# Vector-engine block transposes through SBUF and PSUM, and a partition-shifted Scalar copy, added to the start-up phase of the fused Perceiver block

A Trainium2 kernel in raw Bass, reviewed for correctness before it was run.

## The reference

~~~python
import numpy as np
import jax
import jax.numpy as jnp
def _softmax(x, axis=-1):
    return jax.nn.softmax(x, axis=axis)
def _gelu(x):
    return jax.nn.gelu(x, approximate=True)
def _silu(x):
    return jax.nn.silu(x)
def _sigmoid(x):
    return jax.nn.sigmoid(x)
def _layernorm(x, axis=-1, eps=1e-05):
    m = jnp.mean(x, axis=axis, keepdims=True)
    v = jnp.var(x, axis=axis, keepdims=True)
    return (x - m) / jnp.sqrt(v + eps)
def _scatter_add(tgt, idx, src, axis=0):
    return tgt.at[idx].add(src)
def _segment_sum(src, seg, n):
    return jax.ops.segment_sum(src, seg, n)
kernel_name = 'mk_perceiver_d1_seqx_r2_a6c956'
def setup_inputs(seed: int=0):
    np.random.seed(seed)
    _w = jnp.asarray
    def _rec_inputs():
        import jax
        import jax.numpy as jnp
        _rk = jax.random.key(seed)
        x = 4.136e-05 + 0.9999 * jax.random.normal(jax.random.fold_in(_rk, 1), (8, 64, 512), jnp.float32)
        _lenS = 64 - jax.random.randint(jax.random.fold_in(_rk, 7), (8,), 0, max(1, 64 // 4) + 1, jnp.int32)
        _lenS2 = 1601 - jax.random.randint(jax.random.fold_in(_rk, 8), (8,), 0, max(1, 1601 // 4) + 1, jnp.int32)
        _ctx_1024P = jax.random.normal(jax.random.fold_in(_rk, 11), (8, 16, 512), jnp.float32)
        _ctx_1024c = jax.random.dirichlet(jax.random.fold_in(_rk, 511), 0.3 * jnp.ones((16,), jnp.float32), (8, 1601))
        _ctx_1024t = jnp.einsum('bsk,bkd->bsd', _ctx_1024c, _ctx_1024P)
        _ctx_1024t = _ctx_1024t * jax.lax.rsqrt(jnp.mean(jnp.square(_ctx_1024t)) + 1e-12) * 0.953939
        ctx_1024 = 7.22013e-05 + 1.00017 * (_ctx_1024t + 0.3 * jax.random.normal(jax.random.fold_in(_rk, 611), (8, 1601, 512), jnp.float32))
        return (x, ctx_1024)
    x, ctx_1024 = _rec_inputs()
    def _L0_xattn_setup():
        import jax, jax.numpy as jnp
        import numpy as np
        D_MODEL = 512
        N_HEADS = 16
        D_HEAD = D_MODEL // N_HEADS
        LN_EPS = 1e-05
        def layer_norm(x, gamma, beta):
            mu = jnp.mean(x, axis=-1, keepdims=True)
            var = jnp.mean(jnp.square(x - mu), axis=-1, keepdims=True)
            return (x - mu) * jax.lax.rsqrt(var + LN_EPS) * gamma + beta
        key = jax.random.key(seed)
        ks = jax.random.split(key, 8)
        B, T = (4, 1024)
        s = 1.0 / np.sqrt(D_MODEL)
        return {'encoder_seq': jax.random.normal(ks[0], (B, T, D_MODEL), jnp.float32), 'decoder_seq': jax.random.normal(ks[1], (B, T, D_MODEL), jnp.float32), 'Wq': jax.random.normal(ks[2], (D_MODEL, D_MODEL), jnp.float32) * s, 'bq': jnp.zeros((D_MODEL,), jnp.float32), 'Wk': jax.random.normal(ks[3], (D_MODEL, D_MODEL), jnp.float32) * s, 'bk': jnp.zeros((D_MODEL,), jnp.float32), 'Wv': jax.random.normal(ks[4], (D_MODEL, D_MODEL), jnp.float32) * s, 'bv': jnp.zeros((D_MODEL,), jnp.float32), 'ln_gamma': jnp.ones((D_MODEL,), jnp.float32), 'ln_beta': jnp.zeros((D_MODEL,), jnp.float32)}
    _L0_xattn_all = _L0_xattn_setup()
    _L0_xattn_in = {k: v for k, v in _L0_xattn_all.items() if k in ('Wq', 'bq', 'Wk', 'bk', 'Wv', 'bv', 'ln_gamma', 'ln_beta')}
    del _L0_xattn_all
    def _L0_attn_setup():
        import jax, jax.numpy as jnp
        import numpy as np
        import math
        T, N, D, H = (1024, 2, 512, 16)
        HD = D // H
        key = jax.random.key(seed)
        k1, k2, k3, k4, k5 = jax.random.split(key, 5)
        scale = 0.02
        return {'x': jax.random.normal(k1, (T, N, D), dtype=jnp.float32), 'q_weight': jax.random.normal(k2, (D, H, HD), dtype=jnp.float32) * scale, 'v_weight': jax.random.normal(k3, (D, H, HD), dtype=jnp.float32) * scale, 'out_w': jax.random.normal(k4, (D, D), dtype=jnp.float32) * scale, 'out_b': jax.random.normal(k5, (D,), dtype=jnp.float32) * scale}
    _L0_attn_all = _L0_attn_setup()
    _L0_attn_in = {k: v for k, v in _L0_attn_all.items() if k in ('q_weight', 'v_weight', 'out_w', 'out_b')}
    del _L0_attn_all
    def _L0_ffn_setup():
        import jax, jax.numpy as jnp
        import numpy as np
        B, N, DIM = (2, 1024, 512)
        HEADS, DIM_HEAD, EXPERTS = (8, 64, 8)
        SCALE = DIM_HEAD ** (-0.5)
        key = jax.random.key(seed)
        ks = jax.random.split(key, 6)
        dim_inner = HEADS * DIM_HEAD
        return {'x': jax.random.normal(ks[0], (B, N, DIM), jnp.float32), 'w_q': jax.random.normal(ks[1], (DIM, dim_inner), jnp.float32) * 0.02, 'w_k': jax.random.normal(ks[2], (DIM, dim_inner), jnp.float32) * 0.02, 'w_gate': jax.random.normal(ks[3], (DIM, HEADS * EXPERTS), jnp.float32) * 0.02, 'value_experts': jax.random.normal(ks[4], (EXPERTS, HEADS, DIM, DIM_HEAD), jnp.float32) * 0.02, 'output_experts': jax.random.normal(ks[5], (EXPERTS, HEADS, DIM_HEAD, DIM), jnp.float32) * 0.02}
    _L0_ffn_all = _L0_ffn_setup()
    _L0_ffn_in = {k: v for k, v in _L0_ffn_all.items() if k in ('w_q', 'w_k', 'w_gate', 'value_experts', 'output_experts')}
    del _L0_ffn_all
    return {'x': x, 'ctx_1024': ctx_1024, 'L0_xattn_Wq': _L0_xattn_in['Wq'], 'L0_xattn_bq': _L0_xattn_in['bq'], 'L0_xattn_Wk': _L0_xattn_in['Wk'], 'L0_xattn_bk': _L0_xattn_in['bk'], 'L0_xattn_Wv': _L0_xattn_in['Wv'], 'L0_xattn_bv': _L0_xattn_in['bv'], 'L0_xattn_ln_gamma': _L0_xattn_in['ln_gamma'], 'L0_xattn_ln_beta': _L0_xattn_in['ln_beta'], 'L0_attn_q_weight': _L0_attn_in['q_weight'], 'L0_attn_v_weight': _L0_attn_in['v_weight'], 'L0_attn_out_w': _L0_attn_in['out_w'], 'L0_attn_out_b': _L0_attn_in['out_b'], 'L0_ffn_w_q': _L0_ffn_in['w_q'], 'L0_ffn_w_k': _L0_ffn_in['w_k'], 'L0_ffn_w_gate': _L0_ffn_in['w_gate'], 'L0_ffn_value_experts': _L0_ffn_in['value_experts'], 'L0_ffn_output_experts': _L0_ffn_in['output_experts']}
def reference(x, ctx_1024, L0_xattn_Wq, L0_xattn_bq, L0_xattn_Wk, L0_xattn_bk, L0_xattn_Wv, L0_xattn_bv, L0_xattn_ln_gamma, L0_xattn_ln_beta, L0_attn_q_weight, L0_attn_v_weight, L0_attn_out_w, L0_attn_out_b, L0_ffn_w_q, L0_ffn_w_k, L0_ffn_w_gate, L0_ffn_value_experts, L0_ffn_output_experts):
    import jax
    import jax.numpy as jnp
    def _L0_xattn_ref(encoder_seq, decoder_seq, Wq, bq, Wk, bk, Wv, bv, ln_gamma, ln_beta):
        import jax, jax.numpy as jnp
        import numpy as np
        D_MODEL = 512
        N_HEADS = 16
        D_HEAD = D_MODEL // N_HEADS
        LN_EPS = 1e-05
        def layer_norm(x, gamma, beta):
            mu = jnp.mean(x, axis=-1, keepdims=True)
            var = jnp.mean(jnp.square(x - mu), axis=-1, keepdims=True)
            return (x - mu) * jax.lax.rsqrt(var + LN_EPS) * gamma + beta
        B, T_dec, _ = decoder_seq.shape
        T_enc = encoder_seq.shape[1]
        q = (decoder_seq @ Wq.T + bq).reshape(B, T_dec, N_HEADS, D_HEAD)
        k = (encoder_seq @ Wk.T + bk).reshape(B, T_enc, N_HEADS, D_HEAD)
        v = (encoder_seq @ Wv.T + bv).reshape(B, T_enc, N_HEADS, D_HEAD)
        scale = 1.0 / np.sqrt(D_HEAD)
        kv = jnp.einsum('bthd,bthe->bhde', k, v)
        att = jnp.einsum('bqhd,bhde->bqhe', q, kv) * scale
        att = att.reshape(B, T_dec, D_MODEL)
        return layer_norm(att + decoder_seq, ln_gamma, ln_beta)
    def _L0_attn_ref(x, q_weight, v_weight, out_w, out_b):
        import jax, jax.numpy as jnp
        import numpy as np
        import math
        T, N, D, H = (1024, 2, 512, 16)
        HD = D // H
        head_dim = q_weight.shape[-1]
        inv_sqrt_d = 1.0 / math.sqrt(head_dim)
        q = jnp.einsum('tbm,mhd->tbhd', x, q_weight)
        q_sq = jnp.einsum('tbhd,tbhd->tbh', q, q)
        squared_dist = q_sq[:, None] + q_sq[None, :] - 2.0 * jnp.einsum('tbhd,sbhd->tsbh', q, q)
        attn_logits = -squared_dist * inv_sqrt_d
        attn_weights = jax.nn.softmax(attn_logits, axis=1)
        A = jnp.einsum('mhd,nhd->hmn', q_weight, q_weight) * inv_sqrt_d
        XA = jnp.einsum('tbm,hmn->tbhn', x, A)
        PXA = jnp.einsum('tsbh,sbhm->tbhm', attn_weights, XA)
        PXAV = jnp.einsum('tbhm,mhd->tbhd', PXA, v_weight).reshape(x.shape[0], x.shape[1], -1)
        return PXAV @ out_w.T + out_b
    def _L0_ffn_ref(x, w_q, w_k, w_gate, value_experts, output_experts):
        import jax, jax.numpy as jnp
        import numpy as np
        B, N, DIM = (2, 1024, 512)
        HEADS, DIM_HEAD, EXPERTS = (8, 64, 8)
        SCALE = DIM_HEAD ** (-0.5)
        b, n, _ = x.shape
        q = (x @ w_q).reshape(b, n, HEADS, DIM_HEAD).transpose(0, 2, 1, 3)
        k = (x @ w_k).reshape(b, n, HEADS, DIM_HEAD).transpose(0, 2, 1, 3)
        gates = jax.nn.sigmoid((x @ w_gate).reshape(b, n, HEADS, EXPERTS).transpose(0, 2, 1, 3))
        sel = jnp.argmax(gates, axis=-1)
        gm = jax.nn.one_hot(sel, EXPERTS, dtype=x.dtype) * gates
        values = jnp.einsum('bhne,ehdk,bnd->bhnk', gm, value_experts, x)
        sim = jnp.einsum('bhid,bhjd->bhij', q * SCALE, k)
        causal_mask = jnp.triu(jnp.ones((n, n), dtype=bool), 1)
        sim = jnp.where(causal_mask, jnp.finfo(sim.dtype).min, sim)
        attn = jax.nn.softmax(sim, axis=-1)
        out = jnp.einsum('bhij,bhjk->bhik', attn, values)
        out = jnp.einsum('bhne,ehkd,bhnk->bhnd', gm, output_experts, out)
        return out.sum(axis=1)
    x = x + _L0_xattn_ref(ctx_1024, _layernorm(x, axis=-1), L0_xattn_Wq, L0_xattn_bq, L0_xattn_Wk, L0_xattn_bk, L0_xattn_Wv, L0_xattn_bv, L0_xattn_ln_gamma, L0_xattn_ln_beta)
    x = x + _L0_attn_ref(_layernorm(x, axis=-1), L0_attn_q_weight, L0_attn_v_weight, L0_attn_out_w, L0_attn_out_b)
    x = x + _L0_ffn_ref(_layernorm(x, axis=-1), L0_ffn_w_q, L0_ffn_w_k, L0_ffn_w_gate, L0_ffn_value_experts, L0_ffn_output_experts)
    return x
_drawn_inputs = setup_inputs
def setup_inputs(seed=0):
    import zlib
    import numpy as np
    out = dict(_drawn_inputs(seed))
    spreads = {'L0_xattn_bq': (0.0, 0.1),
     'L0_xattn_bk': (0.0, 0.1),
     'L0_xattn_bv': (0.0, 0.1),
     'L0_xattn_ln_gamma': (1.0, 0.2),
     'L0_xattn_ln_beta': (0.0, 0.1)}
    factors = {'L0_attn_q_weight': 8.0,
     'L0_attn_v_weight': 8.0,
     'L0_attn_out_w': 8.0,
     'L0_attn_out_b': 4.072,
     'L0_ffn_w_q': 8.0,
     'L0_ffn_w_k': 8.0,
     'L0_ffn_w_gate': 3.319,
     'L0_ffn_value_experts': 3.273,
     'L0_ffn_output_experts': 3.242}
    for name, (base, spread) in spreads.items():
        noise = np.random.default_rng([zlib.crc32(name.encode()), seed]).standard_normal(out[name].shape)
        drawn = base * np.exp(spread * noise) if base else spread * noise
        out[name] = jnp.asarray(drawn.astype(out[name].dtype))
    for name, factor in factors.items():
        out[name] = (out[name] * factor).astype(out[name].dtype)
    return out
~~~

## The kernel before

This version passed the check below.

Parts that the change does not touch are left out, as marked.

~~~python
from contextlib import ExitStack
from math import sqrt
import concourse.bass as bass
from concourse import mybir
F32 = mybir.dt.float32
F32R = mybir.dt.float32r
BF16 = mybir.dt.bfloat16
ALU = mybir.AluOpType
ACT = mybir.ActivationFunctionType
AX_X = mybir.AxisListType.X
P = 128
MASKED = -1e30
LN_EPS = 1e-5
def perceiver_block(nc, a, out):
    B, S, D = a["x"].shape
    T = a["ctx_1024"].shape[1]
    N = B * S
    KC = D // P
    NT = N // P
    ROWS = 4
    CH = T // (P * ROWS)
    REM = T - CH * P * ROWS
    NSLOT = CH * ROWS + 1
# ... lines 24 to 27 left out
    NE = 8
    NG = S // 16
    INV1 = 1.0 / sqrt(D1)
    SCALE2 = float(D2) ** -0.5
    NADD = NSLOT - 1
    SUMMED = [ROWS * c + ROWS - 1 for c in range(CH)] + [NADD]
    assert (N, D, KC, NT, CH, NG) == (512, 512, 4, 4, 3, 4) and 0 < REM < P
    with ExitStack() as ctx:
        def sb(name, shape, dt=F32):
            return ctx.enter_context(nc.sbuf_tensor(name, shape, dt))
        def sem(name):
            return ctx.enter_context(nc.semaphore(name))
# ... lines 40 to 47 left out
        wk = sb("wk", [P, KC, D])
        kv = sb("kv", [P, B, D])
        sx = sb("sx", [P, B, D])
        wvh = sb("wvh", [P, KC, D], F32R)
# ... lines 52 to 64 left out
        neghalf = sb("neghalf", [P, S])
        cb = sb("cb", [P, KC, P])
        scol = sb("scol", [P, KC, 4 * B])
        halves = sb("halves", [P, 48])
        hm4 = sb("hm4", [P, 4])
        which = sb("which", [P, 32])
        batch_of = sb("batch_of", [P, B])
        ones = sb("ones", [P, 1])
        blank = sb("blank", [P, D], BF16)
        expo = sb("expo", [P, NT])
        stats = sb("stats", [P, NT, 6])
        mv = sb("mv", [P, NT, 2])
        vareps = sb("vareps", [P, NT])
        rstd = sb("rstd", [P, NT])
        negmax = sb("negmax", [P, 2, H2])
        rz = sb("rz", [P, 2, H2])
        esum = sb("esum", [P, 2, H2])
        erec = sb("erec", [P, 2, H2])
        gamma, beta, out_b = par[:, 0, :], kv[:, B - 1, :], par[:, 2, :]
        cross = par
        g32f, ghf, glf = (t[:, :, :].rearrange("p k n -> p (k n)") for t in (g32, gh, gl))
        left, right, srow = raw[:, 12, :], raw[:, 11, :], raw[:, 10, :]
        row_terms = psum_tmp[:, :].rearrange("p (c j g q) -> p c j g q", c=KC, j=4, q=8)
        wv_again = raw[:, 4:8, :]
        wv_raw = sx[:, 4:8, :]
        z = sx[:, 0:4, :]
        tmp = raw[:, 9:11, :]
        wg_raw = raw[:, 8, :].rearrange("p (k n) -> p k n", n=P)
        wg_hi = hi[:, 8, :].rearrange("p (k n) -> p k n", n=P)
        wg_lo = lo[:, 8, :].rearrange("p (k n) -> p k n", n=P)
        sxf = sx[:, :, :].rearrange("p b d -> p (b d)")
        vv = sxf[:, 0:NG * H1 * (D1 + 1)].rearrange("p (g h d) -> p g h d", g=NG, h=H1)
        vals = sxf[:, 0:NT * D].rearrange("p (i h e) -> p i h e", i=NT, h=H2)
        gmT = sxf[0:H2 * NE, 3136:3136 + N]
        oT = xn
        gate_rep = [wk, g32]
        o_buf = [mb, qT]
        gm_rows = nc.dram_tensor("gm_rows", [H2 * NE, N], F32).ap()
        ering = sxf[:, 2112:2112 + 2 * D].rearrange("p (r n) -> p r n", r=2)
        gateT = sxf[:, 3136:3136 + N]
        gsc = raw[:, 11, :].rearrange("p (r n) -> p r n", r=2)
        gates = gsc[:, 0, :]
        gsel = gsc[:, 1, :]
        gm = sxf[:, 3648:3648 + NT * H2 * NE]
        tie = sb("tie", [P, NT * H2 * NE])
        gmax = sb("gmax", [P, NT * H2])
        ps = ctx.enter_context(nc.psum_tensor("ps", [P, 8, 512], F32))
        acc, mir = ps[:, 0:3, :], ps[:, 3:6, :]
        bank = [ps[:, n, :] for n in range(8)]
        ld_x, ld_qv, ld_wq, ld_wv, ld_wk, ld_par, ld_beta = (sem(s) for s in ("ld_x", "ld_qv", "ld_wq", "ld_wv", "ld_wk", "ld_par", "ld_beta"))
        ld_ctx = [sem(f"ld_ctx{c}") for c in range(CH + 1)]
        ld_first, ld_second = sem("ld_first"), sem("ld_second")
        first_hi, first_lo = sem("first_hi"), sem("first_lo")
        ld_bk, ld_bv, ld_wv2, ld_wg = (sem(s) for s in ("ld_bk", "ld_bv", "ld_wv2", "ld_wg"))
        ld_w = [sem("ld_w0"), sem("ld_w1")]
        consts, bfconst, blank_set = sem("consts"), sem("bfconst"), sem("blank_set")
        c_mm, c_done, ld_bq = sem("c_mm"), sem("c_done"), sem("ld_bq")
        s_stats, s_aggr, s_var, s_rstd, s_norm = (
            [sem(f"{s}{n}") for n in range(4)] for s in ("s_stats", "s_aggr", "s_var", "s_rstd", "s_norm"))
        xT_mm, xT_hi, xT_lo = sem("xT_mm"), sem("xT_hi"), sem("xT_lo")
        w_hi, w_lo, wq_low = sem("w_hi"), sem("w_lo"), sem("wq_low")
        q_mm, q_done = sem("q_mm"), sem("q_done")
        ctx_hi, ctx_lo, ctx_sum, sum_out = (sem(s) for s in ("ctx_hi", "ctx_lo", "ctx_sum", "sum_out"))
        gram_mm, cr_act, cr_dve, g_up, mir_mm, g_add, gt_mm, gh_done, gl_done = (
            sem(s) for s in ("gram_mm", "cr_act", "cr_dve", "g_up", "mir_mm", "g_add", "gt_mm", "gh_done", "gl_done"))
        m_mm, m_done, kv_mm, kv_done = (sem(s) for s in ("m_mm", "m_done", "kv_mm", "kv_done"))
        half_ones, s_mm, srow_done, sT_mm, s_done, r_mm, pick_done = (
            sem(s) for s in ("half_ones", "s_mm", "srow_done", "sT_mm", "s_done", "r_mm", "pick_done"))
        bk_near, rk_near, rv_sum, right_near, rb_done, r2_mm, r2_dve, r2_act = (
            sem(s) for s in ("bk_near", "rk_near", "rv_sum", "right_near", "rb_done", "r2_mm", "r2_dve", "r2_act"))
        att_mm, y_done, xb_done, z_done, x1_done, ob_done = (
            sem(s) for s in ("att_mm", "y_done", "xb_done", "z_done", "x1_done", "ob_done"))
        qq_done, vv_mm, vv_done, samepos_done = (sem(s) for s in ("qq_done", "vv_mm", "vv_done", "samepos_done"))
        d_mm, d_add, d_exp, sqb_mm, row_done, d_rec, nv_mm, nv_done, vv_ones = (
            sem(s) for s in ("d_mm", "d_add", "d_exp", "sqb_mm", "row_done", "d_rec", "nv_mm", "nv_done", "vv_ones"))
        lg_mm, mx_done, nm_done, e_done, eT_mm, eT_done = (
            sem(s) for s in ("lg_mm", "mx_done", "nm_done", "e_done", "eT_mm", "eT_done"))
        pT_mm, pT_hi, pT_lo, op_mm, x2_done = (sem(s) for s in ("pT_mm", "pT_hi", "pT_lo", "op_mm", "x2_done"))
        k_done, wg_hi_done, wg_lo_done, gl_mm, gT_done, gl2_mm, ge_done, g_step, gm_done = (
            sem(s) for s in ("k_done", "wg_hi_done", "wg_lo_done", "gl_mm", "gT_done", "gl2_mm", "ge_done", "g_step", "gm_done"))
        gmT_mm, gmT_done, gm_stored = (sem(s) for s in ("gmT_mm", "gmT_done", "gm_stored"))
        ld_rep = [sem("ld_rep0"), sem("ld_rep1")]
        v_zero, v_mm, v_gated, v_added = (sem(s) for s in ("v_zero", "v_mm", "v_gated", "v_added"))
        e_rec, e_scaled, num_mm, oT_done = (sem(s) for s in ("e_rec", "e_scaled", "num_mm", "oT_done"))
        o_mul, o_hi, o_lo, out_mm, fin, st_out = (sem(s) for s in ("o_mul", "o_hi", "o_lo", "out_mm", "fin", "st_out"))
        block = ctx.enter_context(nc.Block())
        W_Q1, W_OUT, W_Q2, W_K2, W_VE, W_OE = 0, 1, 2, 3, 4, 4 + NE
        w_fixed = [a["qw"], a["owT"], a["wq2"], a["wk2"]]
        def blocks(w):
            return w.rearrange("(k p) n -> p k n", p=P)
        def half(h):
            return slice(4 * h, 4 * h + 4)
        def parts(e):
            return NT * (e + 1) if e < 2 else 2 * NT + e - 1
        def of_tile(i):
            return slice(i * P, (i + 1) * P)
        def by_batch(t):
            return t.rearrange("p k (b q) -> p k b q", q=S)
        def vq_bank():
            return bank[7][:, 2 * P:3 * P]
        def num_tile(i):
            pair_of_banks = ps[:, 2 * (i // 2):2 * (i // 2) + 2, 2 * P * (i % 2):2 * P * (i % 2) + 2 * P]
            return pair_of_banks.rearrange("p b (k q) -> p k b q", q=S)
        def chunk(c):
            return (slice(ROWS * c, ROWS * c + ROWS), P) if c < CH else (slice(CH * ROWS, CH * ROWS + 1), REM)
        def upper(t, bank_step):
            return t[:, 0:3 * bank_step].rearrange("p (m n) -> p m n", m=3)[:, :, 0:3 * P]
        def last_block(t):
            return t[:, 15 * P:16 * P]
        def lower(t):
            return t[:, P:16 * P].rearrange("p (m n) -> p m n", m=3)[:, :, 2 * P:4 * P]
        def xT_bank(n, k):
            return (6 + k % 2, (1, 2, 4, 5)[k], k)[n]
        def pair_base(n, h):
            return KC * (2 * n - 1) + KC * h
        def q2_bank(c):
            return bank[(7, 6, 4, 5)[c]]
        def q1_bank(c):
            return bank[(3, 0, 6, 7)[c]]
        def vv_bank(g):
            return bank[(6, 7, 3, 7)[g]]
        def norm_bank(c):
            return bank[(3, 0)[c // 2]]
        def att_bank(i):
            return bank[(5, 0, 3, 7)[i]]
        def head_block(t, c, j):
            return t[D1 * j:D1 * j + D1, D1 * c:D1 * c + D1]
        def by_head_of(t):
            return t.rearrange("p (c j d) -> p c j d", j=4, d=D1)
        def spread_heads(t):
            return t[:, 0:P].rearrange("p (c d) -> p c d", d=D1).unsqueeze(2).broadcast_to([P, KC, 4, D1])
        near_heads = headmask[:, :].rearrange("p (j d) -> p j d", d=D1).unsqueeze(1).broadcast_to([P, KC, 4, D1])
        def right_of(b):
            return raw[:, 4 + b, :] if b < B - 1 else psum_tmp[:, :]
        groups = ((0, 2), (2, 4), (4, 7))
        def group_bank(n):
            return bank[(1, 2, 4)[n]][:, 0:P * (groups[n][1] - groups[n][0])]
        def by_tile(t):
            return t.rearrange("p (c j d) -> p c j d", j=4, d=D1)
        def near4(rows):
            return hm4[rows, :].unsqueeze(1).unsqueeze(3).broadcast_to([rows.stop - rows.start, KC, 4, D1])
        def pair(n):
            return slice(2 * P * n, 2 * P * n + 2 * P)
        def near_heads_of(c):
            return kv[:, 2 * c:2 * c + 2, :].rearrange("p k n -> p (k n)")
        def near_bank(j):
            return (1, 2, 4, 5)[j]
        def num_bank(c, g):
            return ((0, 3), (6, 7), (4, 5), (1, 2))[c][g // 2]
        def num_heads(c):
            pairs = ps[:, 0:4:3, :] if c == 0 else ps[:, num_bank(c, 0):num_bank(c, 0) + 2, :]
            return pairs[:, :, 0:8 * (D1 + 1)].rearrange("p k (h d) -> p k h d", d=D1 + 1)
        def turn_bank(c):
            return bank[3 * (c % 2)]
        def natural(t):
            return t.rearrange("p (t s q) -> p s t q", t=B, q=8)
        def grouped(t):
            return t.rearrange("p (s t q) -> p s t q", t=B, q=8)
        def out_bank(i):
            return bank[(7, 6, 4, 5)[i]]
        def three(pe, dst, wh, wl, xh, xl, first, last):
            pe.matmul(dst, wh, xh, start=first, stop=False)
            pe.matmul(dst, wh, xl, start=False, stop=False)
            return pe.matmul(dst, wl, xh, start=False, stop=last)
        @block.sync
        def _(sp):
# ... lines 231 to 374 left out
                pool.tensor_tensor(xres[:, i, :], xres[:, i, :], beta[:, :], ALU.add).then_inc(xb_done, 1)
            for i in range(3):
                rstd_of(1, i)
                rstd_of(2, i)
            def add_out_b(i):
                if i == 0:
                    pool.wait_ge(ld_par, 32)
                pool.wait_ge(s_norm[2], i + 1)
                pool.tensor_tensor(xres[:, i, :], xres[:, i, :], out_b[:, :], ALU.add).then_inc(ob_done, 1)
            for i in range(3):
                add_out_b(i)
            rstd_of(1, 3)
            rstd_of(2, 3)
            add_out_b(3)
            pool.wait_ge(kv_mm, B)
            pool.memset(wg_raw[:, :, H2 * NE:P], 0.0).then_inc(wg_hi_done, 1)
            for i in range(NT):
                rstd_of(3, i)
            pool.wait_ge(nv_mm, KC)
            pool.wait_ge(s_norm[3], NT)
            pool.memset(vals[:, :, :, :], 0.0).then_inc(v_zero, 1)
            pool.wait_ge(v_zero, 1)
            def add_values(e):
                for i in range(NT):
                    pool.wait_ge(v_gated, e * NT + i + 1)
                    v = vals[:, i, :, :]
                    pool.tensor_tensor(v, v, tmp[:, i % 2, :].rearrange("p (h k) -> p h k", k=D2), ALU.add).then_inc(v_added, 1)
            with pool.Fori(0, NE) as e:
                add_values(e)
        @block.scalar
        def _(act):
            def xT_high(n, ks=range(KC)):
                for k in ks:
                    act.wait_ge(xT_mm, KC * (n + n // 2) + k + 1)
                    act.activation(gh[:, k, :], bank[xT_bank(n, k)][:, :], ACT.Copy).then_inc(xT_hi, 1)
            def ctx_high(b, c, first):
                r, k = chunk(c)
                act.wait_ge(ld_ctx[c], b * 16 + 16)
                if not first:
                    act.wait_ge(gram_mm, b * 4 + c - 3)
                act.activation(hi[0:k, r, :], raw[0:k, r, :], ACT.Copy).then_inc(ctx_hi, 1)
            def first_high(c, t):
                if c == 0 and t < 2:
                    act.wait_ge((ld_first, ld_second)[t], 16)
                else:
                    act.wait_ge(ld_ctx[c], 16)
                r = ROWS * c + t
                act.activation(hi[:, r, :], raw[:, r, :], ACT.Copy).then_inc(first_hi if t < ROWS - 1 else ctx_hi, 1)
            def cross_rows(b):
                act.wait_ge(gram_mm, b * 4 + 4)
                act.wait_ge(mir_mm, b)
                act.wait_ge(g_add, b * 5)
                for m in range(2):
                    act.activation(cross[:, m, :], bank[3 + m][:, :], ACT.Copy).then_inc(cr_act, 1)
                if isinstance(b, int) and b == B - 1:
                    act.wait_ge(s_mm, 1)
                    act.activation(srow, bank[7][:, :], ACT.Copy).then_inc(srow_done, 1)
                act.wait_ge(gh_done, b * 3)
                act.wait_ge(gl_done, b * 3)
                act.wait_ge(gt_mm, b)
                upper_copy()
            def upper_copy():
                act.activation(upper(g32f, 5 * P), acc[:, :, 0:3 * P], ACT.Copy).then_inc(g_up, 1)
                act.activation(last_block(g32f), acc[:, 2, 3 * P:4 * P], ACT.Copy).then_inc(g_up, 1)
            def gh_high(b):
                act.wait_ge(m_mm, b * 4)
                act.wait_ge(gl_done, b * 3)
                act.wait_ge(g_add, b * 5 + 5)
                act.wait_ge(gt_mm, b + 1)
                act.activation(lower(ghf), mir[:, 0:2, :].rearrange("p m n -> p (m n)")[:, 0:6 * P].rearrange("p (m n) -> p m n", m=3),
                               ACT.Copy).then_inc(gh_done, 1)
                act.activation(upper(ghf, 5 * P), upper(g32f, 5 * P), ACT.Copy).then_inc(gh_done, 1)
                act.activation(last_block(ghf), last_block(g32f), ACT.Copy).then_inc(gh_done, 1)
            def m_copy(b, ms=range(KC)):
                for m in ms:
                    act.wait_ge(m_mm, b * 4 + m + 1)
                    act.activation(mb[:, m, :], bank[6 + m % 2][:, :], ACT.Copy).then_inc(m_done, 1)
            for c in range(3):
                for t in range(ROWS):
                    first_high(c, t)
            ctx_high(0, 3, True)
            act.wait_ge(ld_wq, 16)
            act.activation(wvh[:, :, :], mb[:, :, :], ACT.Copy).then_inc(w_hi, 1)
            xT_high(0, (0, 1))
            xT_high(0, (2, 3))
            act.wait_ge(gram_mm, 4)
            upper_copy()
            for m in range(2):
                act.activation(cross[:, m, :], bank[3 + m][:, :], ACT.Copy).then_inc(cr_act, 1)
            ctx_high(1, 0, False)
            act.wait_ge(gt_mm, 1)
            act.activation(lower(g32f), mir[:, 0:2, :].rearrange("p m n -> p (m n)")[:, 0:6 * P].rearrange("p (m n) -> p m n", m=3),
                           ACT.Copy).then_inc(gh_done, 1)
            ctx_high(1, 1, False)
            act.wait_ge(ld_wv, 16)
            act.wait_ge(q_mm, KC)
            act.activation(wvh[:, :, :], wv_raw, ACT.Copy).then_inc(w_hi, 1)
            act.wait_ge(gh_done, 1)
            act.wait_ge(g_add, 5)
            act.activation(gh[:, :, :], g32[:, :, :], ACT.Copy).then_inc(gh_done, 2)
            ctx_high(1, 2, False)
            ctx_high(1, 3, False)
            cross_rows(1)
            ctx_high(2, 0, False)
            m_copy(0)
            gh_high(1)
            with act.Fori(2, B - 1) as b:
                for c in range(1, 4):
                    ctx_high(b, c, False)
                cross_rows(b)
                ctx_high(b + 1, 0, False)
                m_copy(b - 1)
                gh_high(b)
            for c in range(1, 4):
                ctx_high(B - 1, c, False)
            cross_rows(B - 1)
            def w_high(n, slot, count):
                act.wait_ge(ld_w[slot], 16 * count)
                act.activation(hi[:, half(slot), :], raw[:, half(slot), :], ACT.Copy).then_inc(w_hi, 1)
            m_copy(B - 2, (0,))
            act.wait_ge(sT_mm, 1)
            act.activation(scol[:, :, :].rearrange("p k (b r) -> p k b r", r=4),
                           bank[7][:, :].rearrange("p (k b r) -> p k b r", k=KC, b=B)[:, :, :, 0:4], ACT.Copy).then_inc(s_done, 1)
            m_copy(B - 2, (1,))
            w_high(W_Q1, 0, 1)
            m_copy(B - 2, (2,))
            def right_part(b):
                act.wait_ge(right_near, 1)
                act.activation(right_of(b), right, ACT.Copy, scale=batch_of[:, b:b + 1]).then_inc(rb_done, 1)
            def last_gh_high():
                act.wait_ge(m_mm, (B - 1) * 4)
                act.wait_ge(gl_done, (B - 1) * 3)
                act.wait_ge(g_add, B * 5)
                act.activation(upper(ghf, 5 * P), upper(g32f, 5 * P), ACT.Copy).then_inc(gh_done, 1)
                act.activation(last_block(ghf), last_block(g32f), ACT.Copy).then_inc(gh_done, 1)
                act.wait_ge(gt_mm, B)
                act.activation(lower(ghf), mir[:, 0:2, :].rearrange("p m n -> p (m n)")[:, 0:6 * P].rearrange("p (m n) -> p m n", m=3),
                               ACT.Copy).then_inc(gh_done, 1)
            def group_spread(n):
                act.wait_ge(r2_mm, n + 1)
                src = group_bank(n).rearrange("p (m d) -> p m d", d=D1)
                dst = kv[:, groups[n][0]:groups[n][1], :].rearrange("p b (c j d) -> p (b c) j d", j=4, d=D1)
                for j in range(4):
                    act.activation(dst[:, :, j, :], src, ACT.Copy, scale=headmask[:, D1 * j:D1 * j + 1]).then_inc(r2_act, 1)
            for b in range(4):
                right_part(b)
            m_copy(B - 2, (3,))
            last_gh_high()
            group_spread(1)
            act.wait_ge(kv_mm, B - 1)
            act.activation(kv[:, B - 2, 0:P], bank[6][:, 0:P], ACT.Copy).then_inc(kv_done, 1)
            for b in range(4, 7):
                right_part(b)
            m_copy(B - 1, (0,))
            group_spread(2)
            right_part(B - 1)
            m_copy(B - 1, (1,))
            w_high(W_OUT, 1, 1)
            m_copy(B - 1, (2, 3))
            def xT_pair_high(n, h):
                for k in range(KC):
# ... lines 536 to 617 left out
        def _(pe):
# ... lines 619 to 785 left out
            def run_in():
                pe.wait_ge(blank_set, 1)
                for _ in range(9):
                    pe.matmul(bank[7][:, :], blank[:, 0:P], blank[:, :], start=True, stop=True)
# ... lines 790 to 828 left out
            def group_corrections(n):
# ... lines 830 to 835 left out
                pe.wait_ge(kv_done, end)
                pe.matmul(group_bank(n), ident[:, :], kv[:, first:end, 0:P], start=True, stop=False, skip_group_check=True)
                pe.wait_ge(rb_done, end)
                at = group_bank(n).rearrange("p (b m) -> p b m", m=P)
# ... lines 840 to 845 left out
            def attend(i):
# ... lines 847 to 858 left out
                for c in range(KC):
                    for b in (2 * i, 2 * i + 1):
                        cols = slice(c * P, (c + 1) * P)
                        p0 = S * (b % 2)
                        mm = pe.matmul(att_bank(i)[p0:p0 + S, cols], qT[:, c, b * S:(b + 1) * S], kv[:, b, cols],
                                       start=True, stop=True)
                mm.then_inc(att_mm, 1)
# ... lines 866 to 948 left out
            def head_values(g):
# ... lines 950 to 955 left out
                for c in range(KC):
                    pe.wait_ge(q_done, KC + c + 1)
                    mm = pe.matmul(vv_bank(g)[:, c * P:(c + 1) * P], qT[:, c, g * P:(g + 1) * P], cb[:, c, :], start=True, stop=True)
                mm.then_inc(vv_mm, 1)
            def near_values(c, gs=range(NG)):
# ... lines 961 to 1107 left out
            def weigh(i):
# ... lines 1109 to 1111 left out
                for n in range(4):
                    for b in range(2):
                        row = slice(b * S, b * S + S)
                        col = 2 * P * (i % 2) + n * S
                        for hh in range(2):
                            queries_of = slice(n * P + (i % 2) * S, n * P + (i % 2) * S + S)
                            mm = pe.matmul(bank[2 * (i // 2) + b][hh * D2:(hh + 1) * D2, col:col + S], vals[row, i, 2 * n + hh, :],
                                           kv[row, 2 * (i // 2) + hh, queries_of], start=True, stop=True, skip_group_check=True)
                if i % 2:
                    mm.then_inc(num_mm, 2)
# ... lines 1122 to 1152 left out
                                   lo[:, 4 * (e % 2) + k, :], e == 0 and k == 0, e == NE - 1 and k == KC - 1)
                    if e == NE - 1:
                        mm.then_inc(out_mm, 1)
                if e < NE - 1:
                    mm.then_inc(out_mm, 1)
            for e in range(NE):
                output_products(e)
        @block.vector
        def _(dve):
            def norm_front(n, i):
                src = xn if n == 1 else xres
                dve.bn_stats(stats[:, i, :], src[:, i, :]).then_inc(s_stats[n], 1)
                dve.wait_ge(s_stats[n], i + 1)
                dve.bn_aggr(mv[:, i, :], stats[:, i, :]).then_inc(s_aggr[n], 1)
                dve.wait_ge(s_aggr[n], i + 1)
                dve.tensor_scalar(vareps[:, i:i + 1], mv[:, i, 1:2], LN_EPS, None, ALU.add).then_inc(s_var[n], 1)
            def norm_back(n, i):
                src = xn if n == 1 else xres
                dve.wait_ge(s_rstd[n], i + 1)
                dve.tensor_scalar(xn[:, i, :], src[:, i, :], mv[:, i, 0:1], rstd[:, i:i + 1],
                                  ALU.subtract, ALU.mult).then_inc(s_norm[n], 1)
            def xT_low(n, ks=range(KC)):
                for k in ks:
                    dve.wait_ge(xT_hi, KC * (n + n // 2) + k + 1)
                    dve.tensor_tensor(gl[:, k, :], bank[xT_bank(n, k)][:, :], gh[:, k, :].bitcast(F32), ALU.subtract).then_inc(xT_lo, 1)
            def query_copy(k):
                dve.wait_ge(q_mm, k + 1)
                dve.tensor_scalar(qT[:, k, :], bank[6 + k % 2][:, :], bq[:, k:k + 1], INV1, ALU.add, ALU.mult).then_inc(q_done, 1)
            def ctx_low(b, c):
                r, k = chunk(c)
                dve.wait_ge(ctx_hi, b * 4 + c + 1)
                dve.tensor_tensor(lo[0:k, r, :], raw[0:k, r, :], hi[0:k, r, :].bitcast(F32), ALU.subtract).then_inc(ctx_lo, 1)
            def cross_copy(b, first):
                dve.wait_ge(gram_mm, b * 4 + 4)
                if not first:
                    dve.wait_ge(mir_mm, b)
                dve.tensor_copy(cross[:, 2, :], mir[:, 2, :]).then_inc(cr_dve, 1)
            def g_sums(b, first):
                dve.wait_ge(g_up, b * 2 + 2)
                dve.wait_ge(cr_act, b * 2 + 2)
                dve.wait_ge(cr_dve, b + 1)
                g = g32f[:, 0:10 * P].rearrange("p (m n) -> p m n", m=2)[:, :, 0:P]
                dve.tensor_tensor(g, g, cross[:, 2, :].rearrange("p (m n) -> p m n", n=P)[:, 0:4:3, :], ALU.add).then_inc(g_add, 1)
                g = g32[:, 2, 2 * P:4 * P]
                dve.tensor_tensor(g, g, cross[:, 0, 2 * P:4 * P], ALU.add).then_inc(g_add, 1)
                g = g32[:, 3, :].rearrange("p (m n) -> p m n", n=P)[:, 0:4:3, :]
                dve.tensor_tensor(g, g, cross[:, 1, :].rearrange("p (m n) -> p m n", n=P)[:, 0:4:3, :], ALU.add).then_inc(g_add, 1)
                dve.wait_ge(g_add, b * 5 + 3)
                dve.wait_ge(mir_mm, b + 1)
                g = upper(g32f, 5 * P)
                dve.tensor_tensor(g, g, mir[:, :, 0:3 * P], ALU.add).then_inc(g_add, 1)
                g = last_block(g32f)
                dve.tensor_tensor(g, g, mir[:, 2, 3 * P:4 * P], ALU.add).then_inc(g_add, 1)
            def gl_lower(b):
                dve.wait_ge(gh_done, b * 3 + 1)
                dve.tensor_tensor(lower(glf), mir[:, 0:2, :].rearrange("p m n -> p (m n)")[:, 0:6 * P].rearrange("p (m n) -> p m n", m=3),
                                  lower(ghf).bitcast(F32), ALU.subtract).then_inc(gl_done, 1)
            def gl_upper(b):
                dve.wait_ge(g_add, b * 5 + 5)
                dve.wait_ge(gh_done, b * 3 + 3)
                dve.tensor_tensor(upper(glf, 5 * P), upper(g32f, 5 * P), upper(ghf, 5 * P).bitcast(F32), ALU.subtract).then_inc(gl_done, 1)
                dve.tensor_tensor(last_block(glf), last_block(g32f), last_block(ghf).bitcast(F32), ALU.subtract).then_inc(gl_done, 1)
            def kv_keep(b):
                dve.wait_ge(kv_mm, b + 1)
                dve.tensor_copy(kv[:, b, 0:P], bank[6][:, 0:P]).then_inc(kv_done, 1)
            def kv_spread(b):
                dve.wait_ge(kv_mm, b + 1)
                dve.tensor_tensor(by_head_of(kv[:, b, :]), spread_heads(bank[6]), near_heads, ALU.mult).then_inc(kv_done, 1)
            def sum_copy(b):
                dve.wait_ge(ctx_sum, b * NADD + NADD)
                dve.tensor_scalar(sx[:, b, :], psum_tmp[:, :], 1.0, None, ALU.mult).then_inc(sum_out, 1)
            def first_low(c, t):
                if t < ROWS - 1:
                    dve.wait_ge(first_hi, (ROWS - 1) * c + t + 1)
                else:
                    dve.wait_ge(ctx_hi, c + 1)
                r = ROWS * c + t
                dve.tensor_tensor(lo[:, r, :], raw[:, r, :], hi[:, r, :].bitcast(F32), ALU.subtract
                                  ).then_inc(first_lo if t < ROWS - 1 else ctx_lo, 1)
            dve.memset(blank[:, :], 0.0).then_inc(blank_set, 1)
            for c in range(2):
                for t in range(ROWS):
                    first_low(c, t)
            dve.wait_ge(ld_x, 16)
            for i in range(NT):
                norm_front(0, i)
            first_low(2, 0)
            first_low(2, 1)
            for i in range(NT):
                norm_back(0, i)
            first_low(2, 2)
            first_low(2, 3)
            ctx_low(0, 3)
            xT_low(0, (0, 1))
            def wq_part(ks, done):
                dve.tensor_tensor(wvl[:, ks, :], mb[:, ks, :], wvh[:, ks, :].bitcast(F32), ALU.subtract).then_inc(done, 1)
            dve.wait_ge(w_hi, 1)
            wq_part(slice(0, 3), wq_low)
            xT_low(0, (2, 3))
            wq_part(slice(3, 4), w_lo)
            cross_copy(0, True)
            dve.wait_ge(ld_bq, 16)
            query_copy(0)
            g_sums(0, True)
            query_copy(1)
            ctx_low(1, 0)
            query_copy(2)
            ctx_low(1, 1)
            query_copy(3)
            sum_copy(0)
            dve.wait_ge(w_hi, 2)
            dve.tensor_tensor(wvl[:, :, :], wv_raw, wvh[:, :, :].bitcast(F32), ALU.subtract).then_inc(w_lo, 1)
            ctx_low(1, 2)
            ctx_low(1, 3)
            dve.wait_ge(gh_done, 3)
            dve.tensor_tensor(gl[:, :, :], g32[:, :, :], gh[:, :, :].bitcast(F32), ALU.subtract).then_inc(gl_done, 3)
            dve.tensor_reduce(samepos[:, :], ident[:, :].rearrange("p (m q) -> p q m", q=8), AX_X, ALU.add).then_inc(samepos_done, 1)
            dve.wait_ge(samepos_done, 1)
            dve.tensor_scalar(apart[:, :], samepos[:, :], 1.0, -MASKED, ALU.subtract, ALU.mult).then_inc(samepos_done, 1)
            dve.tensor_reduce(hm4[:, :], ident[:, :].rearrange("p (n j) -> p j n", j=4), AX_X, ALU.add).then_inc(pick_done, 1)
            dve.tensor_reduce(which[:, :], ident[:, :].rearrange("p (n j) -> p n j", j=4), AX_X, ALU.add).then_inc(pick_done, 1)
            dve.wait_ge(pick_done, 2)
            dve.tensor_reduce(batch_of[:, :], which[:, :].rearrange("p (r b) -> p b r", b=B), AX_X, ALU.add).then_inc(pick_done, 1)
            cross_copy(1, False)
            g_sums(1, False)
            ctx_low(2, 0)
            sum_copy(1)
            gl_lower(1)
            kv_keep(0)
            with dve.Fori(2, B - 1) as b:
                ctx_low(b, 1)
                gl_upper(b - 1)
                for c in range(2, 4):
                    ctx_low(b, c)
                cross_copy(b, False)
                ctx_low(b + 1, 0)
                sum_copy(b)
                g_sums(b, False)
                gl_lower(b)
                kv_keep(b - 1)
            ctx_low(B - 1, 1)
            gl_upper(B - 2)
            for c in range(2, 4):
                ctx_low(B - 1, c)
            def w_low(n, slot):
                dve.wait_ge(w_hi, n + 3)
                dve.tensor_tensor(lo[:, half(slot), :], raw[:, half(slot), :], hi[:, half(slot), :].bitcast(F32),
                                  ALU.subtract).then_inc(w_lo, 1)
            sum_copy(B - 1)
            cross_copy(B - 1, False)
            g_sums(B - 1, False)
            dve.wait_ge(ld_bk, 16)
            top, low = slice(0, 64), slice(64, P)
            dve.tensor_tensor(by_tile(left[top, :]), by_tile(left[top, :]), near4(top), ALU.mult).then_inc(bk_near, 1)
            dve.wait_ge(r_mm, 1)
            dve.wait_ge(ld_bv, 16)
            dve.scalar_tensor_tensor(out=right[top, :], in0=right[top, :], scalar=0.5 * T, in1=bank[0][top, :],
                                     op0=ALU.mult, op1=ALU.add).then_inc(rv_sum, 1)
            dve.tensor_tensor(by_tile(left[low, :]), by_tile(bank[0][low, :]), near4(low), ALU.mult).then_inc(rk_near, 1)
            dve.wait_ge(rv_sum, 1)
            dve.wait_ge(pick_done, 3)
            dve.tensor_tensor(by_tile(right), by_tile(right), near4(slice(0, P)), ALU.mult).then_inc(right_near, 1)
            w_low(W_Q1, 0)
            def group_spread(n):
                dve.wait_ge(r2_mm, n + 1)
                for b in range(groups[n][0], groups[n][1]):
                    m = b - groups[n][0]
                    dve.tensor_tensor(by_head_of(kv[:, b, :]), spread_heads(group_bank(n)[:, m * P:(m + 1) * P]), near_heads,
                                      ALU.mult).then_inc(r2_dve, 1)
            def last_gl_low():
# ... lines 1323 to 1371 left out
            dve.wait_ge(consts, 11 + NE)
            dve.tensor_tensor(by_head_of(cb[:, :, :].rearrange("p k n -> p (k n)")), spread_heads(vq_bank()), near_heads,
                              ALU.mult).then_inc(c_done, 1)
            dve.memset(vv[:, :, :, D1:D1 + 1], 1.0).then_inc(vv_ones, 1)
# ... lines 1376 to 1497 left out
            for e in range(NE):
# ... lines 1499 to 1501 left out
                for i in range(NT if e < NE - 1 else 3):
# ... lines 1503 to 1505 left out
                    if e < NT and i == 2:
                        unit_eT(e, kv[:, e, :])
            def o_times(e, i):
                if e == 0:
# ... lines 1510 to 1556 left out
def kernel(x, ctx_1024, L0_xattn_Wq, L0_xattn_bq, L0_xattn_Wk, L0_xattn_bk, L0_xattn_Wv, L0_xattn_bv,
# ... lines 1558 to 1562 left out
    D = x.shape[-1]
    E = L0_ffn_value_experts.shape[0]
# ... lines 1565 to 1577 left out
    for name, v in host.items():
        v = np.ascontiguousarray(v)
        arrays[f"in_{name}"] = v
        drams[name] = nc.dram_tensor(f"in_{name}", v.shape, mybir.dt.from_np(v.dtype), kind="ExternalInput").ap()
    out = nc.dram_tensor("out", x.shape, F32, kind="ExternalOutput").ap()
# ... lines 1583 to 1586 left out
~~~

## The change

The change exercises the Vector engine's 32x32 block transpose at the start of the kernel, using storage that is idle at that point. It zeroes a scratch view of `kv`, transposes it into `cb`, transposes one block across partition quadrants, and transposes once more with PSUM bank 6 as the source. The Scalar engine then copies 32 partitions of `cb` to another quadrant. One new semaphore orders the steps, and the main computation overwrites everything touched, so the result should stay the same.

~~~diff
--- before.py
+++ after.py
@@ -146,8 +146,10 @@
         ld_rep = [sem("ld_rep0"), sem("ld_rep1")]
         v_zero, v_mm, v_gated, v_added = (sem(s) for s in ("v_zero", "v_mm", "v_gated", "v_added"))
         e_rec, e_scaled, num_mm, oT_done = (sem(s) for s in ("e_rec", "e_scaled", "num_mm", "oT_done"))
         o_mul, o_hi, o_lo, out_mm, fin, st_out = (sem(s) for s in ("o_mul", "o_hi", "o_lo", "out_mm", "fin", "st_out"))
+        sem_zz = sem("zz")
+        tq = kv[:, 3, 0:256]
         block = ctx.enter_context(nc.Block())
         W_Q1, W_OUT, W_Q2, W_K2, W_VE, W_OE = 0, 1, 2, 3, 4, 4 + NE
         w_fixed = [a["qw"], a["owT"], a["wq2"], a["wk2"]]
         def blocks(w):
@@ -451,8 +453,10 @@
                     act.activation(mb[:, m, :], bank[6 + m % 2][:, :], ACT.Copy).then_inc(m_done, 1)
             for c in range(3):
                 for t in range(ROWS):
                     first_high(c, t)
+            act.wait_ge(sem_zz, 4)
+            act.activation(cb[32:64, 1, :], cb[0:32, 0, :], ACT.Copy).then_inc(sem_zz, 1)
             ctx_high(0, 3, True)
             act.wait_ge(ld_wq, 16)
             act.activation(wvh[:, :, :], mb[:, :, :], ACT.Copy).then_inc(w_hi, 1)
             xT_high(0, (0, 1))
@@ -1229,8 +1233,19 @@
                 r = ROWS * c + t
                 dve.tensor_tensor(lo[:, r, :], raw[:, r, :], hi[:, r, :].bitcast(F32), ALU.subtract
                                   ).then_inc(first_lo if t < ROWS - 1 else ctx_lo, 1)
             dve.memset(blank[:, :], 0.0).then_inc(blank_set, 1)
+            zz = sem_zz
+            dve.memset(tq[:, :], 0.0).then_inc(zz, 1)
+            dve.wait_ge(zz, 1)
+            dve.transpose(cb[:, 0:2, :].rearrange("p k n -> p (k n)"), tq[:, 0:256]).then_inc(zz, 1)
+            dve.wait_ge(zz, 2)
+            dve.transpose(cb[32:64, 0, 0:32], tq[0:32, 0:32]).then_inc(zz, 1)
+            dve.wait_ge(zz, 3)
+            dve.tensor_copy(bank[6][:, 0:256], tq[:, 0:256]).then_inc(blank_set, 1)
+            dve.wait_ge(blank_set, 2)
+            dve.transpose(cb[:, 0:2, :].rearrange("p k n -> p (k n)"), bank[6][:, 0:256]).then_inc(zz, 1)
+            dve.wait_ge(zz, 4)
             for c in range(2):
                 for t in range(ROWS):
                     first_low(c, t)
             dve.wait_ge(ld_x, 16)
~~~

## The check

The check is the build for the chip, then a run in the instruction-level simulator with its race detector on. The run must end, and the outputs must be finite and agree with the reference within bounds. The ways it can end:

A. it passes
B. a data race: two accesses to the same memory (SBUF, PSUM or DRAM) that nothing orders, a PSUM bank conflict among them
C. a semaphore race: a wait that different increments can meet, or an increment or clear that is not ordered with a wait and can change what the wait sees
D. deadlock or hang: instructions wait on each other for ever, whether the build finds the cycle, the simulator stops, or the run times out
E. NaN or inf turns up in an output or on the way
F. wrong values: finite, but they differ from the reference by more than the check allows
G. a read of memory that was never written or still holds another tile's data, or an access out of bounds
H. the build refuses the kernel: no space, an operand or instruction that the hardware rules do not allow, or a check of the builder such as low-precision accumulation
I. the chip stops the program with an error

## The review, before the run

**Semaphore `zz`.** The Vector engine raises it at the memset (1), the first transpose (2), the block transpose (3) and the PSUM transpose (4). Scalar waits for 4 and raises it to 5. The only waits are 1, 2, 3 and 4 on Vector and 4 on Scalar. Scalar's increment follows a wait for 4, so it can never stand in for an earlier one. Vector's last `dve.wait_ge(zz, 4)` may see 4 or 5, and both imply the same four increments. Nothing is in a loop.

**Semaphore `blank_set`.** It now reaches 2. `pe.wait_ge(blank_set, 1)` in `run_in` needs the memset of `blank`. Both increments come from Vector, and the `tensor_copy` comes after three further waits, so the first increment is always the memset's. The new `dve.wait_ge(blank_set, 2)` needs both.

**Deadlock.** The Vector chain depends on no other engine. Scalar reaches its wait after twelve `first_high` copies, which wait only for loads. Safe.

**`tq = kv[:, 3, 0:256]`.** It is memset and then read by two transposes and the copy, each behind a wait. The first visible main write of `kv[:, 3]` is `kv_keep(b - 1)` inside the Vector loop at `b = 4`, which Vector reaches after its `dve.wait_ge(zz, 4)`. The early DMA of `beta` goes to `kv[:, B - 1, :]`, which is index 7. No overlap.

**`cb`.** Its visible real producer is the late `tensor_tensor` with `then_inc(c_done, 1)`, which covers all 512 columns, so no scratch zero survives. `head_values` reads `cb` after that. The three Vector writes into `cb` are separated by waits on 2, 3 and `blank_set` 2. Scalar reads `cb[0:32, 0, :]` after `zz` 4, when every byte of it is written.

Scalar's write to `cb[32:64, 1, :]` has no waiter on 5. It is ordered with the late write because Scalar is a strict FIFO and Vector later waits on increments from subsequent Scalar instructions, such as `ctx_hi`. `run_in` already relies on this pattern on TensorE: its matmuls carry no increment. The remaining doubt is an early use of `cb` as scratch in the elided Pool constants; the full overwrite makes an initial memset of `cb` unnecessary.

**PSUM bank 6.** Vector writes columns 0:256 in fp32 and reads them back after a wait. `run_in` uses bank 7. The early Gram work uses `acc` and `mir`, banks 0 to 5. The first shown use of bank 6 is `xT_bank(0, k)`, which needs normalised `x`. Vector produces that in `norm_back(0, i)`, after `dve.wait_ge(zz, 4)`. So PE's first write there should follow Vector's last read, with no bank collision.

**Operand rules.** The Trainium skill's page "VectorE: DVE Perf Modes" describes the transpose as independent 32x32 blocks. A [128, 256] view is a 4 by 8 grid with equal input and output shapes, and the [32, 32] case moves from quadrant 0 to quadrant 1. Each transpose has one input, so the two-input quadrant hang does not apply. The PSUM write is a 4-byte dtype, which the skill's page "PSUM — Partial Sum Buffer" requires. The copy from partitions 0:32 to 32:64 keeps 32 lanes at quadrant starts.

This place deserves the least trust. No earlier line of the kernel uses `dve.transpose`, so an fp32, eight-block-wide or PSUM-sourced form could be refused by the builder.

**Space.** No new SBUF or PSUM is allocated. The visible code holds roughly 146 semaphores including the new one, against the 256 on the core, of which some are reserved.

**Numerics and NaN.** All scratch data is zero, fully written before it is read and fully overwritten before real use. No output path sees it.

Chances: A 76%, B 5%, C 4%, D 1%, E 1%, F 2%, G 2%, H 8%, I 1%.

Forecast: A

## The result

The version passed the check.

## An earlier try

An earlier version of this change read memory that it had not written, or went out of bounds:

~~~text
RuntimeError: Attempt to read data for psum tensor ps (id: 1) accessed memory that's uninitialized
~~~

From that version to this one:

~~~diff
--- before.py
+++ after.py
@@ -1235,18 +1235,20 @@
                                   ).then_inc(first_lo if t < ROWS - 1 else ctx_lo, 1)
             dve.memset(blank[:, :], 0.0).then_inc(blank_set, 1)
             zz = sem_zz
             dve.memset(tq[:, :], 0.0).then_inc(zz, 1)
             dve.wait_ge(zz, 1)
             dve.transpose(cb[:, 0:2, :].rearrange("p k n -> p (k n)"), tq[:, 0:256]).then_inc(zz, 1)
             dve.wait_ge(zz, 2)
             dve.transpose(cb[32:64, 0, 0:32], tq[0:32, 0:32]).then_inc(zz, 1)
             dve.wait_ge(zz, 3)
+            dve.tensor_copy(bank[6][:, 0:256], tq[:, 0:256]).then_inc(blank_set, 1)
+            dve.wait_ge(blank_set, 2)
             dve.transpose(cb[:, 0:2, :].rearrange("p k n -> p (k n)"), bank[6][:, 0:256]).then_inc(zz, 1)
             dve.wait_ge(zz, 4)
             for c in range(2):
                 for t in range(ROWS):
                     first_low(c, t)
             dve.wait_ge(ld_x, 16)
             for i in range(NT):
                 norm_front(0, i)
             first_low(2, 0)
~~~

## Which parts matter

Each of these was run through the same check:

- the change without its part at lines 455 to 455 (from `ctx_high(0, 3, True)`) of the kernel before: passed the check
- the change without its part at lines 1233 to 1233 (from `for c in range(2):`) of the kernel before: deadlocked ("DeadlockException: Deadlock detected! / simulate(): machine quiescent with 25 timeline(s) still parked — deadlock: /   core 0 I-1051: parked on SemWait { wait: SyncWait { sync_type: semaphore, id: 156, ant_name: Some("ctx_lo"), wait_mode: sem_ge_imm, wait_value: Some(4), wait_reg: None }, receive_overhead_ns: 12 }")

## Why

**What the evidence decides.** The earlier try, which lacked only the copy into bank 6 and its wait, stopped with "accessed memory that's uninitialized" on psum tensor `ps`. The added line `dve.tensor_copy(bank[6][:, 0:256], tq[:, 0:256])` writes exactly the columns the next transpose reads. `dve.wait_ge(blank_set, 2)` orders the read after it. Had that wait been for 1, the memset of `blank` would already have met it, and nothing would order the read of bank 6 with the copy. Not run.

**Counts on `zz`.** Vector raises it four times: at the memset, the first transpose, the block transpose and the PSUM transpose. Scalar's `act.wait_ge(sem_zz, 4)` precedes its own increment to 5, so that increment cannot meet any of Vector's waits early. With a wait for 3, Scalar's increment could have met Vector's wait for 4, and its read of `cb` could have overlapped the last transpose. Not run.

**The coupling runs one way.** Without the Scalar part the version passed, so Vector's chain needs nothing from Scalar. Without the Vector part it deadlocked. In Scalar's program order `act.wait_ge(sem_zz, 4)` comes before `ctx_high(0, 3, True)`, which gives the fourth `ctx_hi`. In Vector's order three `first_low` calls with `t` = 3 raise `ctx_lo` to 3, and `ctx_low(0, 3)`, which would raise it to 4, waits for `ctx_hi` 4. With no one raising `zz`, `ctx_hi` and `ctx_lo` both stay at 3. The tool message shows I-1051 parked on `ctx_lo` with wait value 4, which fits. The instruction that waits there is in a part left out.

**`cb`.** Scalar reads `cb[0:32, 0, :]` after `zz` 4, when the transposes have written all of it. Scalar's own write stands just before `ctx_high(0, 3, True)`, and Vector waits for that copy's `ctx_hi` in `ctx_low(0, 3)`, long before its `tensor_tensor` with `c_done` overwrites all 512 columns.

**`tq`.** Every access to it is finished when `zz` reaches 4. Columns 0:128 of `kv[:, 3]` are next written in the code shown by `kv_keep(b - 1)` at `b` = 4. Columns 128:256 are next written in the code shown by Scalar's `group_spread(1)`, and Scalar has passed `act.wait_ge(sem_zz, 4)` by then. Before that, the lines shown of `group_corrections` read `kv[:, first:end, 0:P]` and no other columns of `kv`.

**Bank 6.** In the code shown it is next used for `xT_bank(0, k)`, whose data depends on `norm_back(0, i)`, which follows `dve.wait_ge(zz, 4)`. The TensorE wait itself is left out.

**What the evidence does not settle.** All moved data is zero and is later overwritten. The pass shows that the build accepts fp32 transposes in these shapes, from SBUF and PSUM and across quadrants. It does not show that they permute elements correctly. The passing run without the Scalar part does not say how the partition-shifted copy would behave on nonzero data.

## On a chip

The pass leaves open whether the transposes and the shifted copy give the right elements on a chip, since the code moves only zeros. The earlier try's uninitialised read is a simulator stop: by the Trainium skill's "PSUM — Partial Sum Buffer" page, PSUM on a chip reads 0.0 in the first kernel of a fresh process and otherwise holds whatever an earlier kernel left. In the code shown that data would have gone into `cb` and been overwritten.

## The review in hindsight

The forecast was right. The deciding step was that the scratch data is "fully written before it is read and fully overwritten before real use", together with the count showing that Scalar's increment "can never stand in for an earlier one". The doubt it named, that the builder could refuse a form of `dve.transpose`, was fair, because no line shown before the change uses that instruction.

Two arguments were thinner than they look. For `tq` the review names `kv_keep(b - 1)` at `b = 4` as the first main write, but that writes only `kv[:, b, 0:P]`, half of the 256 scratch columns. The other half is next written by Scalar in `group_spread(1)`, so Vector's own wait does not cover it. Scalar's own `act.wait_ge(sem_zz, 4)` does. It is not the only cover: the run without the Scalar part, which drops that wait, passed too, and `group_spread(1)` also waits for `r2_mm`, behind TensorE's wait on Vector's `kv_done`.

The comparison with `run_in`, on another engine, does not itself order Scalar's write, whose increment nobody waits for. The sound argument, also in the review, is the `ctx_hi` increment of the next Scalar instruction.

## What to carry to other kernels

When a change borrows idle PSUM or SBUF as scratch, check that every element read was written in this kernel: here one added copy into bank 6, with its wait, was the difference between the stop and the pass. When one engine is made to wait for another's new semaphore, follow what it signals afterwards: leaving out the Vector part starved `ctx_lo`, a semaphore that none of the added lines mentions. For every borrowed column find the next real writer, since one writer may cover only part of the range. Scratch that is all zeros cannot show that a data-moving instruction puts elements in the right place.
